# A change to a kernel

A Trainium2 kernel in raw Bass. Each change is traced through the code before it is run; then its result is given, and at the end why.

## The inputs

From the reference program:

~~~python
kernel_name = 'mk_macaron_d2_jaxref_r8_5182d2'
~~~

The reference program's inputs, by name, type and shape:

~~~text
L0_attn_hidden_states: float32 [2, 1024, 256]
L0_attn_Wq: float32 [256, 256]
L0_attn_Wk: float32 [256, 256]
L0_attn_Wv: float32 [256, 256]
L0_attn_Wo: float32 [256, 256]
L0_ffn_proj1: float32 [1024, 256]
L0_ffn_proj1_bias: float32 [1024]
L0_ffn_proj2: float32 [256, 1024]
L0_ffn_proj2_bias: float32 [256]
L0_ffn_gate_w: float32 [256, 8]
L1_attn_Wq: float32 [2048, 256]
L1_attn_Wk: float32 [512, 256]
L1_attn_Wv: float32 [512, 256]
L1_attn_Wo: float32 [256, 2048]
L1_attn_bo: float32 [256]
L1_ffn_W1: float32 [6, 1024, 256]
L1_ffn_B1: float32 [6, 1024]
L1_ffn_W2: float32 [6, 256, 1024]
L1_ffn_B2: float32 [6, 256]
L1_ffn_LN_G: float32 [5, 256]
L1_ffn_LN_B: float32 [5, 256]
~~~

## The kernel

This version passes the check below. Parts that the changes do not touch are left out, as marked.

~~~python
from contextlib import ExitStack
import concourse.bass as bass
import numpy as np
from concourse import mybir
from concourse.alu_op_type import AluOpType as ALU
PART = 128
BATCH, SEQ, DIM = 2, 1024, 256
TOKENS = BATCH * SEQ
HIDDEN = 1024
BLOCKS = 6
CHUNK = 512
CHUNKS = TOKENS // CHUNK
TILES = TOKENS // PART
TPC = CHUNK // PART
# ... lines 15 to 17 left out
HEADS = 16
# ... lines 19 to 21 left out
GROUP = 4
GROUPS = BATCH * HEADS // GROUP
QT = SEQ // PART
# ... lines 25 to 35 left out
HROW = PART // 2
# ... lines 37 to 39 left out
STACK = 3 * HD0
# ... lines 41 to 45 left out
def build(nc, a):
    f32, f32r, i32, bf16 = mybir.dt.float32, mybir.dt.float32r, mybir.dt.int32, mybir.dt.bfloat16
    ACT = mybir.ActivationFunctionType
    AX = mybir.AxisListType
    ctx = ExitStack()
    with ctx:
        def sb(name, shape, dt=f32, stack=ctx):
            return stack.enter_context(nc.sbuf_tensor(name, shape, dt))
        def sem(name):
            return ctx.enter_context(nc.semaphore(name))
# ... lines 56 to 65 left out
        rows = sb("rows", [PART, 1 + 2 * BLOCKS, DIM])
# ... lines 67 to 121 left out
        nmx = sb("nmx", [PART, 2, PART], f32, att)
# ... lines 123 to 133 left out
        QK = [(q_xb[:, :, :], k_xb[:, :, :]), xT_QK[0], (q_own[:, :, :], k_own[:, :, :]), xT_QK[1]]
        qk_dram = nc.dram_tensor("qk_dram", (2, DIM, 2, TOKENS), f32, kind="Internal").ap()
        ps = ctx.enter_context(nc.psum_tensor("ps", [PART, 8, CHUNK], f32))
# ... lines 137 to 183 left out
        t_ready = sem("t_ready")
        t_exp = sem("t_exp")
        ring_ready = sem("ring_ready")
        ring_high = sem("ring_high")
        ring_free = sem("ring_free")
# ... lines 189 to 209 left out
        qk_loaded = [sem(f"qk_loaded_{s}") for s in range(len(QK))]
        mx_loaded = [[sem(f"mx_loaded_{s}_{p}") for p in range(2)] for s in range(len(QK))]
# ... lines 212 to 259 left out
        def wait(e, semaphore, v):
            if positive(v):
                e.wait_ge(semaphore, v)
        def wait_apart(e, *waits):
            for _, v in waits:
# ... lines 265 to 267 left out
            for semaphore, v in waits:
                wait(e, semaphore, v)
        def pe_transpose_chunk(pe, s, banks=TPS):
            pe.wait_ge(xn_ready, s + 1)
            wait(pe, aff_done, s)
# ... lines 273 to 287 left out
        def pe_step(pe, p, at, prev):
            g, s, c, blk, par, kind = at
            opening = first_block(p, at)
            begin = p.k == 0 and c == 0
# ... lines 292 to 299 left out
            def mm1(j):
                wait(pe, gelu_done, HT * g + j + 1 - 4)
# ... lines 302 to 314 left out
            for j in range(HT):
                mm1(j)
                if opening and c == 0 and j == LAG:
                    pe.wait_ge(w_split, 4 * (p.n0 + 1))
                    if p.k == 1:
                        pe.wait_ge(ring_free, len(RING))
# ... lines 321 to 332 left out
        def pe_second(pe, at, j):
            g, s, c, blk, par, kind = at
            pe.wait_ge(low_done, HT * g + j + 1)
            for t in range(TPC):
                if j == 0 and t % 2 == 0:
                    wait(pe, y_free, 2 * g - 1 + t // 2)
                for n, (hp, wp) in enumerate(PARTS):
                    last = nc.tensor.matmul(
# ... lines 341 to 343 left out
                        skip_group_check=True)
# ... lines 345 to 352 left out
        def act_affine(act, s, c, row, banks=TPS):
# ... lines 354 to 363 left out
        def act_step(act, p, at, prev):
# ... lines 365 to 370 left out
            def high(j):
                act.wait_ge(gelu_done, HT * g + j + 1)
                wait(act, mm2_done, HT * g + j + 1 - 4)
# ... lines 374 to 390 left out
        def dve_take(dve, p, at):
            g, s, c, blk, par, kind = at
            tiles = bass.ds(c * TPC, TPC)
# ... lines 394 to 414 left out
        def dve_norm(dve, s, c, inner, xb_made, before, chunks=1, early=None, first=False):
# ... lines 416 to 424 left out
            tiles = TPC * chunks
            def src(t):
# ... lines 427 to 447 left out
            def apply(chunk):
                assert n[0] == NORM_LINKS
                if not early:
                    wait(dve, tr_ready, s + chunk)
                elif chunk:
                    dve.wait_ge(*early)
                if not isinstance(xb_made, int) or xb_made > 0:
                    wait(dve, xb_ready, xb_made + chunk)
# ... lines 456 to 472 left out
        def dve_step(dve, p, at, prev):
# ... lines 474 to 478 left out
            parts, late, opening = [], [], first_block(p, at)
            if opening and c < 2:
                if c == 0:
                    late_norm[:] = dve_first_norms(dve) if p.k == 0 else dve_late_norm(dve, p)
                late = late_norm[:-1] if c == 0 else late_norm[-1:]
            if prev is not None and prev[5] != "final":
                of = owner(p, prev)
# ... lines 486 to 526 left out
        def dve_early_norm(dve, p):
            if p.k == 1:
                return dve_norm(dve, 0, 0, False, 0, p.norms0 - 2, EARLY, (ring_ready, RING.index(("R", 0, 1)) + 1))
            turned = (misc_ready, uses(GROUPS - 1, "n", 1, 1) + 1)
# ... lines 531 to 549 left out
        def pool_xb(pool, s, c, blk, scaled):
            wait_apart(pool, (xn_ready, s + 1))
            tiles = bass.ds(c * TPC, TPC)
            def row(r):
# ... lines 554 to 626 left out
        def in_order(engine, heads, first=0, last=GROUP, closing=None):
            todo = []
            for h in heads:
                for word in ORDER[engine].split():
                    item = word.strip("'-0123456789")
# ... lines 632 to 663 left out
        def key_tile(m):
            qc, kt = (0, m) if m < 4 else (1, m - 4)
# ... lines 666 to 685 left out
        def opening_items(e, engine):
            p, at = phase(2), tail(phase(2))
            g, s, c = at[:3]
            if engine == "pe":
                def turned():
# ... lines 691 to 705 left out
        def closing_items(e, engine):
# ... lines 707 to 709 left out
            if engine == "dve":
                norm = dve_early_norm(e, p)
                def begin():
                    e.wait_ge(misc_free, A1_MISC * (GROUPS - 2))
# ... lines 714 to 717 left out
        def projection_bank(which, half, i1, h=0):
# ... lines 719 to 723 left out
        def a1_piece(part, which, h=0, k=0):
# ... lines 725 to 729 left out
        def pe_att(pe, i1):
            i, b, g = group_of(i1)
            def scores(h, qt):
                u, width = GROUP * i + h, (qt + 1) * PART
                wait(pe, exp_done, QT * u + BANK_USED[qt])
# ... lines 735 to 739 left out
                for bank in range((width + CHUNK - 1) // CHUNK):
                    n = min(CHUNK, width - bank * CHUNK)
                    dst = ps[:, base + bank, 0:n]
                    q, k = slice(qt * PART, (qt + 1) * PART), slice(bank * CHUNK, bank * CHUNK + n)
                    diagonal = bank == qt // 4
# ... lines 745 to 751 left out
            def transpose(h, m):
                u, (qc, kt, q0) = GROUP * i + h, key_tile(m)
                if kt == 0:
                    pe.wait_ge(exp_done, QT * u + 4 * qc + 4)
                wait(pe, pt_low, 12 * u + m - 1)
# ... lines 757 to 760 left out
            def product(h, m):
# ... lines 762 to 765 left out
                if kt == 0:
                    wait(pe, ctx_low, 2 * u + qc)
                cols = slice(q0 * PART, CHUNK)
                for n, (vp, pp) in enumerate(PARTS):
                    last = nc.tensor.matmul(ps[:, AV_PS, cols], v_sb[:, vp, kt, :], pT[:, pp, m % PT_SLOTS, cols],
                                            start=kt == 0 and n == 0, stop=kt == 3 + 4 * qc and n == 2)
                last.then_inc(av_done, 1)
            def project(which, h, half):
                pe.wait_ge(w1_split, 10 * i1 + A1_PIECE[which] + h + 1)
                pe.wait_ge(xT_ready, S_ATT[1] - (2 if isinstance(i1, int) and i1 == 0 else 0))
                if projection_bank(which, half, i1, h) != MISC_PS:
                    wait(pe, exp_done, QT * GROUP * i - 1)
                elif (which, h, half) in (("v", 0, 0), ("q", 0, 0)):
                    pe.wait_ge(misc_free, uses(i1, which, h, half) - 1)
                else:
                    wait(pe, misc_free, uses(i1, which, h, half))
                first = True
                for wp, xp in PARTS:
                    for k in range(KD):
                        last = nc.tensor.matmul(ps[:, projection_bank(which, half, i1, h), :], a1_piece(wp, which, h, k),
# ... lines 786 to 789 left out
            def transpose_early(h, n):
                c, k = n // KD, n % KD
                pe.wait_ge(xn_early, EARLY + c + 1)
                wait(pe, misc_free, uses(i1, "n", h, n))
                for t in range(TPC):
                    last = nc.tensor.transpose(ps[:, MISC_PS, t * PART:(t + 1) * PART],
                                               xn[:, t, k * PART:(k + 1) * PART], ident[:])
                last.then_inc(misc_ready, 1)
            def transpose_values(h, r):
                wait(pe, misc_free, uses(i1, "w", h, r))
                for t in range(TPC):
                    last = nc.tensor.transpose(ps[:, MISC_PS, t * PART:(t + 1) * PART],
                                               xTf[:, r, t * PART:(t + 1) * PART], ident[:])
                last.then_inc(misc_ready, 1)
            def out_tiles(t0, weight, done):
                for t in range(2):
                    for n, (cp, wp) in enumerate(PARTS):
                        last = nc.tensor.matmul(ps[:, MISC_PS, t * DIM:(t + 1) * DIM],
                                                ctxT[:, cp, (t0 + t) * PART:(t0 + t + 1) * PART], weight(wp),
                                                start=t == 0 and n == 0, stop=n == 2, skip_group_check=True)
# ... lines 810 to 815 left out
            return dict(s=scores, t=transpose, m=product, wo=head_output, w=transpose_values, n=transpose_early,
                        q=lambda h, half: project("q", h, half), k=lambda h, half: project("k", h, half),
                        v=lambda h, half: project("v", h, half))
        def act_att(act, i1):
            i, b, g = group_of(i1)
            def exp(h, qt):
                u = GROUP * i + h
                act.wait_ge(max_ready, QT * u + qt + 1)
                wait(act, pt_ready, 12 * (u - 1) + (12 if qt >= 4 else 4))
                nc.scalar.activation(p_rows(qt), score_view(qt), ACT.Exp,
                                     bias=negmax[:, h % 2, qt:qt + 1],
                                     accum_out=rowsum[:, h % 2, qt:qt + 1]).then_inc(exp_done, 1)
            def high(h, m):
                u, q0 = GROUP * i + h, key_tile(m)[2]
                act.wait_ge(pt_ready, 12 * u + m + 1)
                wait(act, av_done, 12 * u + m + 1 - PT_SLOTS)
                nc.scalar.activation(pT[:, 0, m % PT_SLOTS, q0 * PART:],
                                     ps[:, T_BANKS[m % 2], q0 * PART:],
                                     ACT.Copy).then_inc(pt_high, 1)
            def ctx_part(h, qc):
                u, cols = GROUP * i + h, slice(qc * CHUNK, (qc + 1) * CHUNK)
                act.wait_ge(av_done, 12 * u + 4 + 8 * qc)
                wait(act, misc_ready, uses(i1, "wo", h - 1, 2 * qc + 1) + 1)
                nc.scalar.activation(ctxT[:, 0, cols], ps[:, AV_PS, :], ACT.Copy).then_inc(ctx_high, 1)
            def projected(which, h, half):
                act.wait_ge(misc_ready, uses(i1, which, h, half) + 1)
                if which == "w":
                    wait(act, av_done, 12 * GROUP * i - 4 * (1 - half))
                    dst = v_sb[:, 0, 4 * half:4 * half + 4, :].rearrange("p t n -> p (t n)")
                else:
                    wait(act, s_ready, QT * (GROUP * i + h - (which == "q")))
                    dst = (k_sb if which == "k" else q_sb[:, h % 2])[:, 0, half * CHUNK:(half + 1) * CHUNK]
                src = ps[:, projection_bank(which, half, i1, h), :]
                nc.scalar.activation(dst, src, ACT.Copy).then_inc(misc_high, 1)
            def early(h, n):
                c, k = n // KD, n % KD
                act.wait_ge(misc_ready, uses(i1, "n", h, n) + 1)
                nc.scalar.activation(xT[:, 0, k, c * CHUNK:(c + 1) * CHUNK], ps[:, MISC_PS, :], ACT.Copy)\
# ... lines 854 to 857 left out
        def dve_att(dve, i1):
            i, b, g = group_of(i1)
            def maximum(h, qt):
                dve.wait_ge(s_ready, QT * (GROUP * i + h) + qt + 1)
                nc.vector.tensor_reduce(negmax[:, h % 2, qt:qt + 1], score_view(qt), AX.X, ALU.max,
                                        negate=True).then_inc(max_ready, 1)
            def inverse(h, qt):
                dve.wait_ge(exp_done, QT * (GROUP * i + h) + qt + 1)
                nc.vector.reciprocal(rowinv[:, h % 2, qt:qt + 1], rowsum[:, h % 2, qt:qt + 1])\
                    .then_inc(inv_ready, 1)
            def low(h, m):
                q0 = key_tile(m)[2]
                dve.wait_ge(pt_high, 12 * (GROUP * i + h) + m + 1)
                nc.vector.tensor_tensor(pT[:, 1, m % PT_SLOTS, q0 * PART:],
                                        ps[:, T_BANKS[m % 2], q0 * PART:],
                                        pT[:, 0, m % PT_SLOTS, q0 * PART:].bitcast(f32),
                                        ALU.subtract).then_inc(pt_low, 1)
            def ctx_part(h, qc):
                u, cols = GROUP * i + h, slice(qc * CHUNK, (qc + 1) * CHUNK)
                dve.wait_ge(ctx_high, 2 * u + qc + 1)
                nc.vector.tensor_tensor(ctxT[:, 1, cols], ps[:, AV_PS, :],
                                        ctxT[:, 0, cols].bitcast(f32), ALU.subtract).then_inc(ctx_low, 1)
            def projected(which, h, half):
                dve.wait_ge(misc_high, A1_HIGHS * i1 + HIGHS[which_group(i1)][which, h, half] + 1)
                cols = slice(half * CHUNK, (half + 1) * CHUNK)
                whole, rest = (v_sb[:, part, 4 * half:4 * half + 4, :].rearrange("p t n -> p (t n)") if which == "w"
                               else (k_sb if which == "k" else q_sb[:, h % 2])[:, part, cols] for part in (0, 1))
                src = ps[:, projection_bank(which, half, i1, h), :]
                nc.vector.tensor_tensor(rest, src, whole.bitcast(f32), ALU.subtract).then_inc(misc_free, 1)
            def take_values(h, half):
                dve.wait_ge(misc_ready, uses(i1, "v", h, half) + 1)
                nc.vector.tensor_copy(xTf[:, half, :], ps[:, projection_bank("v", half, i1), :]).then_inc(misc_free, 1)
            def add_head(h, r):
                dve.wait_ge(misc_ready, uses(i1, "wo", h, r) + 1)
                dve.wait_ge(inv_ready, QT * (GROUP * i + h) + 2 * r + 2)
                if h == 0 and r == 0:
                    dve.wait_ge(bo_added, CHUNKS)
                for t in range(2):
                    dst = x[:, bass.ds(b * QT + 2 * r + t, 1), :].rearrange("p o e -> p (o e)")
                    last = nc.vector.scalar_tensor_tensor(dst, ps[:, MISC_PS, t * DIM:(t + 1) * DIM],
                                                          rowinv[:, h % 2, 2 * r + t:2 * r + t + 1], dst,
                                                          ALU.mult, ALU.add)
                last.then_inc(misc_free, 1)
            def early(h, n):
                c, k = n // KD, n % KD
                cols = slice(c * CHUNK, (c + 1) * CHUNK)
                dve.wait_ge(misc_high, A1_HIGHS * i1 + HIGHS[which_group(i1)]["n", h, n] + 1)
                nc.vector.tensor_tensor(xT[:, 1, k, cols], ps[:, MISC_PS, :], xT[:, 0, k, cols].bitcast(f32),
# ... lines 906 to 909 left out
        def last_use(piece):
            return max(n + 1 for uses_ in USES for (which, h, _), n in uses_.items()
                       if which not in "wn" and piece == A1_PIECE["o" if which == "wo" else which] + h)
        a1_raw = wraw_flat.rearrange("p (n e) -> p n e", e=DIM)
        def pool_split_a1(pool, i, first, pieces=range(10)):
            wait_apart(pool, (w1_loaded, 16 * (i + 1)))
            for piece in pieces:
                tile, at = (w_kvq, piece) if piece < 6 else (w_o1, piece - 6)
                cols = slice(at * DIM, (at + 1) * DIM)
# ... lines 919 to 924 left out
        PIECES = [(chunk, qk, half) for chunks, halves in (((0, 1), (0,)), ((0, 1), (1,)), ((2, 3), (0, 1)))
                  for chunk in chunks for half in halves for qk in range(2)]
        N_PIECES = len(PIECES)
        V_FROM, U_FROM = 6, 10
        def a0_split(piece):
            if piece == 3:
                return w_o, slice(0, KD * DIM), slice(V_W + KD * DIM, A0_W)
            cols = (slice(V_W, V_W + KD * DIM), slice(0, 2 * KD * DIM), slice(2 * KD * DIM, V_W))[piece]
# ... lines 933 to 938 left out
        def act_split_a0(act, piece):
            act.wait_ge(a_loaded, 16)
            tile, to, of = a0_split(piece)
            nc.scalar.activation(tile[:, 0, to], xb_flat[:, of], ACT.Copy).then_inc(a_high, 1)
        def dve_split_a0(dve, piece):
            tile, to, of = a0_split(piece)
            dve.wait_ge(a_high, piece + 1)
            nc.vector.tensor_tensor(tile[:, 1, to], xb_flat[:, of], tile[:, 0, to].bitcast(f32), ALU.subtract)\
                .then_inc(a_low, 1)
        def pool_rope_a0(pool):
# ... lines 949 to 955 left out
            for n in range(N_PIECES):
# ... lines 957 to 962 left out
                if n == 0:
                    pool.wait_ge(a_low, 4)
                    ones(QK[0])
                if n == 1:
                    nc.gpsimd.memset(nmx[:], 0.0).then_inc(v_ones, 1)
# ... lines 968 to 973 left out
                if n == V_FROM + 4:
                    pool.wait_ge(proj_ready, 16)
                    pool.wait_ge(v_ready, QT // 2)
                    ones(QK[1])
            pool.wait_ge(proj_ready, 2 * N_PIECES)
            pool.wait_ge(v_ready, TILES // 2)
            for buffer in QK[2:]:
                ones(buffer)
        def sp_project_a0(sp, load):
            def load_heads(g, rows=range(3)):
                if g >= 4 and rows[0] == 0:
                    sp.wait_ge(t_ready, T_GROUP * (g - 3))
                b, first = g // GROUP, g % GROUP * GROUP
                for a in range(2):
                    for qk, parts in enumerate(((0, 0, 1), (0, 1, 0))):
                        for r in rows:
                            row, part = a * HROW + r * HD0, parts[r]
                            sp.dma_start(QK[g % 4][qk][row:row + HD0, :, :].bitcast(f32),
                                         qk_dram[qk, first * HD0:(first + GROUP) * HD0, part, b * SEQ:(b + 1) * SEQ]
                                         .rearrange("(p a d) n -> a d p n", p=2, a=2)[a]).then_inc(qk_loaded[g % 4], 16)
            def load_maxima(g):
                sp.wait_ge(ring_free, RING.index(("N", g)) + 1)
                for h in range(GROUP):
                    for part in range(2):
                        row = h % 2 * HROW + STACK + part
                        sp.dma_start(QK[g % 4][0][row:row + 1, h // 2, :].rearrange("o (t n) -> o t n", n=PART)
                                     .bitcast(f32),
                                     nmT[h * QT:(h + 1) * QT, g % 2, part, :].bitcast(f32))\
                            .then_inc(mx_loaded[g % 4][h // 2], 16)
# ... lines 1003 to 1014 left out
                    sp.wait_ge(k_ones, 2)
                for g, first in enumerate((4, V_FROM + 4)):
                    if first <= n < first + 3:
                        load_heads(g, range(n - first, n - first + 1))
            for g in range(GROUPS):
                if g:
                    load_maxima(g)
                if g == 2:
                    for stored in rope_stored:
                        sp.wait_ge(stored, 16 * N_PIECES // 2)
                if g == 0:
                    sp.wait_ge(k_ones, 3)
                if g == 1:
                    sp.wait_ge(k_ones, 4)
                if g < GROUPS - 2:
                    load_heads(g + 2)
                if g == GROUPS - 3:
                    sp.wait_ge(t_ready, T_GROUP * 5)
                    load(1, 0, xb_raw)
        TILE_STEPS = [(0, kt) for kt in range(4)] + [(1, kt) for kt in (0, 5, 1, 6, 2, 7, 3, 4)]
        ROW_STEPS = [[(4, 0)], None, [(5, 0)], [(6, 0)], [(3, 0)], [(2, 0)], [(1, 0), (5, 1)], None,
# ... lines 1036 to 1041 stand in the diff
            todo, last_t = [], T_GROUP * GROUPS
# ... lines 1043 to 1049 stand in the diff
                    todo.append(("N", g - 1))
            todo.append(("S",))
            norm = {n: (n,) for n in range(6)}
            beside = 0
            def rows_once():
                nonlocal beside
                if beside < T_GROUP + AHEAD:
                    rows_of(beside)
                    beside += 1
            for n in range(N_PIECES):
                for swap in range(2):
                    todo.append(("Q", n, swap))
                    if n >= U_FROM:
                        rows_once()
                    todo.append(("P", n, swap))
                    if n >= U_FROM:
                        rows_once()
                if value_pair(n) is not None:
                    todo.append(("V", value_pair(n)))
                if n >= U_FROM:
                    rows_once()
                todo += [("L", k) for k in norm.get(n, ())]
                if n == V_FROM + 1:
                    todo.append(("G",))
            for j in range(beside, T_GROUP + AHEAD):
                rows_of(j)
            late, steps = {}, last_t // 2
# ... lines 1077 to 1113 stand in the diff
                if word[0] in todo:
                    todo[word[0]](*word[1:])
        def tile_step(s):
            qc, kt = TILE_STEPS[s]
            q0 = max(0, kt - 4 * qc) * PART
            return qc, kt, q0, CHUNK - q0, kt >= 4 * qc
        def row_step(u):
            qt, kc = ROW_STEPS[u][0]
            return min(CHUNK, (qt + 1) * PART - kc * CHUNK), kc == qt // 4
        def ring_bank(item):
            n = RING.index(item)
            return n, ps[:, RING_PS[n % 3], :]
        def pe_attend_a0(pe):
            def ring(item):
                n, bank = ring_bank(item)
                wait(pe, ring_free, n - 2)
                return bank
            def causal(a, dst, turned, part, first=None):
                rows64 = slice(a * HROW, (a + 1) * HROW)
                at = (2 * turned + part) * PART
                return nc.tensor.matmul(dst[:, part * HROW:(part + 1) * HROW], steps_b[rows64, at:at + PART],
                                        steps_b[rows64, 4 * PART:4 * PART + HROW], start=first is True,
                                        stop=part == 1 and first is None, skip_group_check=first is not None)
# ... lines 1137 to 1139 left out
            def piece_terms(n, swap, terms):
                token, seq, qk, half, slot = rope_piece(n)
                at = ((2 * qk + swap) * KD) * DIM + half * PART
                for wp, xp, k in terms:
                    last = nc.tensor.matmul(ps[:, 2 * slot + swap, :],
                                            w_qkv[:, wp, at + k * DIM:at + k * DIM + PART],
                                            xT[:, xp, k, bass.ds(token, CHUNK)], start=(wp, xp, k) == (1, 0, 0),
                                            stop=(wp, xp, k) == (0, 0, KD - 1), skip_group_check=True)
                return last
            TERMS = [(wp, xp, k) for wp, xp in PARTS for k in range(KD)]
            def piece_begin(n, swap):
                pe.wait_ge(a_low, rope_piece(n)[2] + 2)
                pe.wait_ge(xT_ready, S_ATT[0] - (2 if n < 8 else 1 if n < 12 else 0))
                if n >= 2:
                    pe.wait_ge(rope_taken, n - 1)
                piece_terms(n, swap, TERMS[:3])
            def piece(n, swap):
                piece_terms(n, swap, TERMS[3:]).then_inc(proj_ready, 1)
            def values(m):
                if m == 0:
                    pe.wait_ge(aff_done, S_ATT[0] - 1)
                pe.wait_ge(xT_ready, S_ATT[0] - (1 if m < 6 else 0))
                wait(pe, v_taken, m)
                first = True
                for t in range(2):
                    for wp, xp in PARTS:
                        for k in range(KD):
                            tok = slice((2 * m + t) * PART, (2 * m + t + 1) * PART)
                            last = nc.tensor.matmul(ps[:, AV0_PS, t * DIM:(t + 1) * DIM], xT[:, xp, k, tok],
                                                    w_qkv[:, wp, V_W + k * DIM:V_W + (k + 1) * DIM], start=first,
# ... lines 1170 to 1223 stand in the diff
                pe.wait_ge(t_exp, 2 * step + 2)
                if (g, s) == (0, 0):
                    pe.wait_ge(v_taken, TILES // 2)
                    pe.wait_ge(v_ones, 5)
                if kt == 0:
                    wait(pe, ctx_taken, 2 * g + qc)
                for h in range(GROUP):
                    mine = slice(32 * h, 32 * h + 32)
                    at = (g % GROUP * GROUP + h) * VW
                    last = nc.tensor.matmul(ps[mine, AV0_PS, q0:q0 + width],
                                            V_F[g // GROUP][:, kt, at:at + 32],
                                            PT0[step % P_STEPS][:, h, 0:width], start=kt == 0,
                                            stop=(qc, kt) in ((0, 3), TILE_STEPS[-1]), skip_group_check=True)
                last.then_inc(av0_done, 1)
            def turn_maxima(g):
                dst = ring(("N", g))
                pe.wait_ge(max_joined, g + 1)
                nc.tensor.transpose(dst[:, 0:PART], nmx[:, g % 2, :], ident[:]).then_inc(ring_ready, 1)
            def turn_context(g, qc):
                dst = ring(("C", g, qc))
                pe.wait_ge(ctx_taken, 2 * g + qc + 1)
                for t in range(TPC):
                    last = nc.tensor.transpose(dst[:, t * PART:(t + 1) * PART],
                                               ctx_raw[:, qc, t * PART:(t + 1) * PART], ident[:])
                last.then_inc(ring_ready, 1)
            def turn_back(b, k, half):
                dst = ring(("E", b, k, half))
                pe.wait_ge(ring_free, RING.index(("C", GROUP * b + GROUP - 1, 1)) + 1)
                for t in range(TPC):
                    last = nc.tensor.transpose(dst[:, t * PART:(t + 1) * PART],
                                               ctx_n[:, TPC * half + t, k * PART:(k + 1) * PART], ident[:])
                last.then_inc(ring_ready, 1)
            def output(b, r):
                dst = ring(("O", b, r))
                pe.wait_ge(ring_free, RING.index(("E", b, 1, 1)) + 1)
                pe.wait_ge(a_low, 4)
                first = True
                for t in range(2):
                    tok = slice((2 * r + t) * PART, (2 * r + t + 1) * PART)
                    for cp, wp in PARTS:
                        for k in range(KD):
                            last = nc.tensor.matmul(dst[:, t * DIM:(t + 1) * DIM], ctxT0[:, cp, k, tok],
                                                    w_o[:, wp, k * DIM:(k + 1) * DIM], start=first,
                                                    stop=(cp, wp) == (0, 0) and k == KD - 1, skip_group_check=True)
                            first = False
                last.then_inc(ring_ready, 1)
            def turn_early(c, k):
                dst = ring(("R", c, k))
                pe.wait_ge(xn_early, c + 1)
                for t in range(TPC):
                    last = nc.tensor.transpose(dst[:, t * PART:(t + 1) * PART], xn[:, t, k * PART:(k + 1) * PART],
                                               ident[:])
                last.then_inc(ring_ready, 1)
# ... lines 1277 to 1285 stand in the diff
                                     ps[:, 2 * p:2 * p + 2, 0:width], ACT.Exp).then_inc(t_exp, 1)
            def take_context(g, qc):
                act.wait_ge(av0_done, len(TILE_STEPS) * g + 8 * qc + 4)
                if (g, qc) == (0, 0):
                    for stored in rope_stored:
                        act.wait_ge(stored, 16 * N_PIECES // 2)
                if g:
                    act.wait_ge(ring_ready, RING.index(("C", g - 1, qc)) + 1)
                nc.scalar.activation(ctx_raw[:, qc, :], ps[:, AV0_PS, :], ACT.Copy).then_inc(ctx_taken, 1)
            def high_maxima(g):
                n, src = ring_bank(("N", g))
                act.wait_ge(ring_ready, n + 1)
                if g >= 2:
                    for loaded in mx_loaded[(g - 2) % 4]:
                        act.wait_ge(loaded, 64 * ((g - 2) // 4 + 1))
                nc.scalar.activation(nmT[:, g % 2, 0, :], src[0:GROUP * QT, 0:PART], ACT.Copy).then_inc(ring_high, 1)
            def high_context(b, k, half):
                n, src = ring_bank(("E", b, k, half))
                act.wait_ge(ring_ready, n + 1)
                if b:
                    act.wait_ge(ring_ready, RING.index(("O", b - 1, 3)) + 1)
                nc.scalar.activation(ctxT0[:, 0, k, half * CHUNK:(half + 1) * CHUNK], src, ACT.Copy)\
                    .then_inc(ring_high, 1)
            def values(m):
                act.wait_ge(v_ready, m + 1)
                at = 2 * m % QT
                nc.scalar.activation(
                    V_F[2 * m // QT][:, at:at + 2, 0:HEADS * VW].rearrange("p t (h d) -> p t h d", h=HEADS)[:, :, :, 0:HD0],
                    ps[:, AV0_PS, :].rearrange("p (t h d) -> p t h d", t=2, h=HEADS), ACT.Copy).then_inc(v_taken, 1)
            def piece(n, swap):
                slot = n % 2
                if not swap:
                    return
                act.wait_ge(rope_sum, n + 1)
                if n >= 2:
                    act.wait_ge(rope_stored[slot], 16 * (n // 2))
                nc.scalar.activation(rope_hl[:, 0, slot, :], rope[:, 2, slot, :], ACT.Copy)\
                    .then_inc(rope_high, 1)
            def high_early(c, k):
                n, src = ring_bank(("R", c, k))
                act.wait_ge(ring_ready, n + 1)
                nc.scalar.activation(xT[:, 0, k, c * CHUNK:(c + 1) * CHUNK], src, ACT.Copy).then_inc(ring_high, 1)
            run_a0(dict(R=high_early, H=lambda q: entry_high(act, phase(1), (q,)),
# ... lines 1329 to 1347 stand in the diff
                             .rearrange("p (h t) -> p h t", t=QT)[:, :, 4:QT] for c in range(2))
                nc.vector.tensor_tensor(low, low, high, ALU.min).then_inc(max_joined, 1)
            def low_maxima(g):
                _, src = ring_bank(("N", g))
                dve.wait_ge(ring_high, BY_BOTH.index(("N", g)) + 1)
                nc.vector.tensor_tensor(nmT[:, g % 2, 1, :], src[0:GROUP * QT, 0:PART],
                                        nmT[:, g % 2, 0, :].bitcast(f32), ALU.subtract).then_inc(ring_free, 1)
            def normalise(g, qc):
                n, src = ring_bank(("C", g, qc))
                src = src.rearrange("p (t h d) -> p t h d", t=TPC, h=GROUP)
                dve.wait_ge(ring_ready, n + 1)
                if (g, qc) != (0, 0):
                    dve.wait_ge(ring_free, RING.index(("C", g - 1 + qc, 1 - qc)) + 1)
                nc.vector.reciprocal(rec[:], src[:, :, :, HD0:HD0 + 1].rearrange("p t h o -> p t (h o)"))\
                    .then_inc(rec_ready, 1)
                dve.wait_ge(rec_ready, 2 * g + qc + 1)
                at = g % GROUP * GROUP * HD0
                for t in range(TPC):
                    last = nc.vector.tensor_tensor(
                        ctx_n[:, TPC * qc + t, at:at + GROUP * HD0].rearrange("p (h d) -> p h d", h=GROUP),
                        src[:, t, :, 0:HD0], rec[:, t, :].unsqueeze(2).broadcast_to([PART, GROUP, HD0]), ALU.mult)
                last.then_inc(ring_free, 1)
            def low_context(b, k, half):
                _, src = ring_bank(("E", b, k, half))
                cols = slice(half * CHUNK, (half + 1) * CHUNK)
                dve.wait_ge(ring_high, BY_BOTH.index(("E", b, k, half)) + 1)
                nc.vector.tensor_tensor(ctxT0[:, 1, k, cols], src, ctxT0[:, 0, k, cols].bitcast(f32), ALU.subtract)\
                    .then_inc(ring_free, 1)
            def output(b, r):
                n, src = ring_bank(("O", b, r))
                dst = x[:, b * QT + 2 * r:b * QT + 2 * r + 2, :]
                dve.wait_ge(ring_ready, n + 1)
                nc.vector.tensor_tensor(dst, src.rearrange("p (t e) -> p t e", t=2), dst, ALU.add)\
                    .then_inc(ring_free, 1)
            early = dve_early_norm(dve, phase(1))
            def begin_next(part):
                if part == 0:
                    dve.wait_ge(ring_free, RING.index(("O", 0, 3)) + 1)
                early[part]()
            def low_early(c, k):
                _, src = ring_bank(("R", c, k))
                dve.wait_ge(ring_high, BY_BOTH.index(("R", c, k)) + 1)
                cols = slice(c * CHUNK, (c + 1) * CHUNK)
                nc.vector.tensor_tensor(xT[:, 1, k, cols], src, xT[:, 0, k, cols].bitcast(f32), ALU.subtract)\
                    .then_inc(ring_free, 1)
            p, at = phase(0), tail(phase(0))
            norm = dve_norm(dve, at[1], at[2], False, 0, at[1] - p.s0 + p.norms0)
            def piece(n, term):
# ... lines 1396 to 1399 left out
                nc.vector.tensor_tensor(rope[:, term, slot, :], ps[:, 2 * slot + term, :],
# ... lines 1401 to 1409 left out
            run_a0(dict(Y=begin_next, R=low_early, S=lambda: dve_take(dve, p, at), P=piece, L=lambda k: norm[k](),
                        G=lambda: dve_low_input(dve, at[1], at[2]), U=rows, J=join_maxima, N=low_maxima, C=normalise, E=low_context, O=output))
        steps_raw = rb[:, 1:TPC, :].rearrange("p t e -> p (t e)")[:, 0:STEPS]
        ATT_END = {0: (ring_free, len(RING)), 1: (misc_free, A1_MISC * GROUPS + 2 * EARLY)}
# ... lines 1414 to 1421 left out
        def _(sp):
            def load_x(c):
                tiles = slice(c * TPC, (c + 1) * TPC)
                sp.dma_start(x[:, tiles, :], a["x"].rearrange("(t p) e -> p t e", p=PART)[:, tiles, :])\
# ... lines 1426 to 1437 left out
            sp.dma_start(rows[:], a["rows"].partition_broadcast(PART)).then_inc(rows_loaded, 16)
# ... lines 1439 to 1441 left out
            sp.dma_start(steps_raw, a["steps"]).then_inc(lnb_loaded, 16)
# ... lines 1443 to 1448 left out
            for k in range(PHASES):
# ... lines 1450 to 1456 left out
                if k == 3:
# ... lines 1458 to 1460 left out
                    with sp.Fori(1, GROUPS) as i:
# ... lines 1462 to 1464 left out
                if k == 3:
                    sp.wait_ge(w1_split, 10 * GROUPS)
                    load(p.n0, p.tab)
                if k == 1:
                    sp.wait_ge(av0_done, len(TILE_STEPS) * GROUPS)
                    load(p.n0 + 1, 1)
                if p.l1:
                    with sp.Fori(1, p.blocks) as blk:
# ... lines 1473 to 1479 left out
        def _(pool):
# ... lines 1481 to 1489 left out
            nc.gpsimd.tensor_tensor(rows[:, B2_1 + 1:B2_1 + BLOCKS, :], rows[:, B2_1 + 1:B2_1 + BLOCKS, :],
                                    lnb[:], ALU.add).then_inc(rows_ready, 1)
            pool.wait_ge(rows_ready, 1)
            for k in range(PHASES):
# ... lines 1494 to 1496 left out
                if k == 3:
                    pool.wait_ge(mm2_done, HT * (p.g0 - CHUNKS))
                    pool_split_a1(pool, 0, True, range(6))
                    for c in range(CHUNKS):
# ... lines 1501 to 1504 left out
                        tiles = slice(c * TPC, (c + 1) * TPC)
                        nc.gpsimd.tensor_tensor(x[:, tiles, :], x[:, tiles, :], rows[:, BO:BO + 1, :]
                                                .broadcast_to([PART, TPC, DIM]), ALU.add).then_inc(bo_added, 1)
                if k == 3:
                    with pool.Fori(1, GROUPS) as i:
# ... lines 1510 to 1521 left out
        def _(act):
            act.wait_ge(tab_ready, 1)
            nc.scalar.activation(rowsum[:, 0, 0:KD], gT[:, 0:KD], ACT.Gelu)
            for k in range(PHASES):
# ... lines 1526 to 1529 left out
                if k == 3:
                    attention(act, "act", act_att)
                    act.wait_ge(av_done, 12 * GROUP * GROUPS)
# ... lines 1533 to 1540 left out
        def _(dve):
# ... lines 1542 to 1554 left out
        def _(pe):
# ... lines 1556 to 1567 left out
def rotation():
# ... lines 1569 to 1573 left out
    one = np.stack([np.tile(v, (PART // HD0, 1)) for v in (cos, sin)], axis=1)
    return np.concatenate([one * f(HD0 ** -0.5), one], axis=1).astype(f)
def layout(d):
    f = np.float32
    def columns(v):
        return np.ascontiguousarray(v.reshape(-1, PART).T)
    def ffn(w1, w2):
        one = w1.T.reshape(KD, PART, HIDDEN).transpose(1, 0, 2).reshape(PART, -1)
        two = w2.T.reshape(HT, PART, DIM).transpose(1, 0, 2).reshape(PART, -1)
        return np.concatenate([one, two], axis=1)
    def heads(w, swap=False):
        if swap:
            w = w.reshape(HEADS, 2, HD0 // 2, DIM)[:, ::-1].reshape(DIM, DIM)
        return w.T.reshape(KD, PART, DIM).transpose(1, 0, 2).reshape(PART, -1)
    wq, wk, wv, wo = (d[f"L0_attn_{n}"] for n in ("Wq", "Wk", "Wv", "Wo"))
    w_a0 = np.concatenate([heads(wq), heads(wq, True), heads(wk), heads(wk, True), heads(wv), heads(wo)], axis=1)
    row, col, half = np.arange(PART)[:, None] % HROW, np.arange(PART)[None], PART // 2
    steps = np.concatenate([col < row, col < row + half, col > row, col > row + half,
                            MASKED * (col[:, :half] == row)], axis=1).astype(f)
    def columns_of(w):
        return w.T.reshape(KD, PART, HD1).transpose(1, 0, 2).reshape(PART, -1)
    wq1, wk1, wv1, wo1 = (d[f"L1_attn_{n}"] for n in ("Wq", "Wk", "Wv", "Wo"))
    groups = []
    for n in range(KV1):
        rows = slice(n * HD1, (n + 1) * HD1)
        mine = [slice((GROUP * n + h) * HD1, (GROUP * n + h + 1) * HD1) for h in range(GROUP)]
        groups.append(np.concatenate([columns_of(wk1[rows]), columns_of(wv1[rows])]
                                     + [columns_of(wq1[r]) for r in mine] + [wo1[:, r].T for r in mine], axis=1))
    w_a1 = np.stack(groups * BATCH)
    return {
        "w_a0": w_a0, "steps": steps, "w_a1": w_a1, "rot": rotation(), "mask": np.triu(np.full((PART, PART), MASKED, f), 1),
# ... lines 1605 to 1608 left out
        "rows": np.concatenate([d["L0_ffn_proj2_bias"][None], d["L1_attn_bo"][None], d["L1_ffn_B2"],
# ... lines 1610 to 1625 left out
~~~

## The check

Each version is built for the chip and then run in the instruction-level simulator with its race detector on. The run must end, and the outputs must be finite and agree with the reference within bounds. A version can fail by a data race, a semaphore race, a deadlock, NaN or inf, wrong values, a read of memory that it has not written, or a refusal by the build. The simulator fills memory that was never written with NaN and refuses most reads of bytes that still belong to an earlier tile.

## Change 1, to the kernel above

~~~diff
--- before.py
+++ after.py
@@ -1036,6 +1036,9 @@
                      [(7, 0)], [(6, 1)], [(7, 1)], [(0, 0), (4, 1)]]
         T_GROUP = 2 * len(TILE_STEPS)
         AHEAD, AV_LAG = 8, 1
+        ORDER_A0 = ("TTUTTUAUU TTUTTA TUTTTUUAU TTTTUU "
+                    "TTTUUTACA TUTTTUUAUU TTUTTC TUUTAUTT "
+                    "TTUUAUUTT TTUUUUATUTNU TTTTUUAUUA TTTTUUAUU ").replace(" ", "")
         RING_PS = (4, 5, 7)
         AV0_PS = 6
         def plan_a0():
@@ -1043,7 +1046,7 @@
             def rows_of(j):
                 g, (u, p) = j // T_GROUP, divmod(j % T_GROUP, 2)
                 if ROW_STEPS[u]:
-                    todo.append(("U", g, u, p))
+                    todo.extend(("U", g, u, p, a) for a in range(2))
                 if j % T_GROUP == T_GROUP - 1:
                     todo.append(("J", g))
                 if g and j % T_GROUP == 1:
@@ -1077,37 +1080,56 @@
             begin = {0: [("Y", 0)], 1: [("Y", 1)], 2: [("Y", 2), ("H", 0)], 3: [("Y", 3), ("H", 1)],
                      4: [("Y", 4), ("H", 2)], 5: [("Y", 5), ("H", 3)], 6: [("R", 0, 0), ("R", 0, 1)],
                      8: [("Y", 6)], 10: [("R", 1, 0), ("R", 1, 1)]}
-            def rows_beside(i, half):
-                j = T_GROUP + AHEAD + 2 * i + half
-                if j < last_t:
-                    rows_of(j)
-                elif j == last_t + 1:
-                    todo.append(("N", GROUPS - 1))
-            for i in range(steps + AV_LAG):
-                todo += begin.get(i - (GROUPS - 1) * len(TILE_STEPS), [])
-                if i < steps:
-                    todo += [("T", i // len(TILE_STEPS), i % len(TILE_STEPS), p) for p in range(2)]
-                rows_beside(i, 0)
-                if i >= AV_LAG:
-                    g, s = divmod(i - AV_LAG, len(TILE_STEPS))
-                    todo.append(("A", g, s))
-                    qc, kt = TILE_STEPS[s]
-                    if (qc, kt) in ((0, 3), TILE_STEPS[-1]):
-                        todo.append(("X", g, qc))
-                        late.setdefault(i + 1, []).append(("C", g, qc))
-                        if qc and g % GROUP == GROUP - 1:
-                            b = g // GROUP
-                            for n in range(4):
-                                late.setdefault(i + 2 + n // 2, []).append(("E", b, n // 2, n % 2))
-                                late.setdefault(i + 4 + n // 2, []).append(("O", b, n))
-                rows_beside(i, 1)
-                todo += late.pop(i, [])
+            halves = [(u, p, a) for u in range(len(ROW_STEPS)) if ROW_STEPS[u] for p in range(2) for a in range(2)]
+            tile, product, turned, behind, lagging = 0, 0, 1, AV_LAG, []
+            def weigh():
+                nonlocal product
+                g, s = divmod(product, len(TILE_STEPS))
+                qc, kt = TILE_STEPS[s]
+                product += 1
+                todo.append(("A", g, s))
+                if (qc, kt) in ((0, 3), TILE_STEPS[-1]):
+                    todo.append(("X", g, qc))
+                    lagging.append(("C", g, qc))
+            def context():
+                _, g, qc = lagging.pop(0)
+                todo.append(("C", g, qc))
+                i, b = (tile - 1) // 4 if tile < 2 * last_t else steps, g // GROUP
+                for n in range(4 if qc and g % GROUP == GROUP - 1 else 0):
+                    late.setdefault(i + 1 + n // 2, []).append(("E", b, n // 2, n % 2))
+                    late.setdefault(i + 3 + n // 2, []).append(("O", b, n))
+            row = sum(word[0] == "U" for word in todo)
+            for letter in ORDER_A0 * GROUPS:
+                if letter == "T":
+                    i, (p, a) = tile // 4, divmod(tile % 4, 2)
+                    if tile % 4 == 0:
+                        todo += late.pop(i - 1, [])
+                        todo += begin.get(i - (GROUPS - 1) * len(TILE_STEPS), [])
+                    todo.append(("T", i // len(TILE_STEPS), i % len(TILE_STEPS), p, a))
+                    tile += 1
+                elif letter == "U" and row < len(halves) * GROUPS:
+                    todo.append(("U", row // len(halves), *halves[row % len(halves)]))
+                    row += 1
+                    if row % len(halves) == 0:
+                        todo.append(("J", row // len(halves) - 1))
+                elif letter == "N" and turned < GROUPS:
+                    todo.append(("N", turned))
+                    turned += 1
+                elif letter == "A" and behind:
+                    behind -= 1
+                elif letter == "A":
+                    weigh()
+                elif letter == "C" and lagging:
+                    context()
+            while product < steps:
+                weigh()
+            while lagging:
+                context()
             for i in sorted(late):
                 todo += late[i]
             return todo
         PLAN = plan_a0()
-        RING = [item for word in PLAN if word[0] in "UNCEOR"
-                for item in ([(*word, a) for a in range(2)] if word[0] == "U" else [word])]
+        RING = [word for word in PLAN if word[0] in "UNCEOR"]
         BY_BOTH = [item for item in RING if item[0] in "NER"]
         def run_a0(todo):
             for word in PLAN:
@@ -1170,54 +1192,50 @@
                                                     stop=(wp, xp) == (0, 0) and k == KD - 1, skip_group_check=True)
                             first = False
                 last.then_inc(v_ready, 1)
-            def rows(g, u, p):
+            def rows(g, u, p, a):
                 width, diagonal = row_step(u)
-                if (g, u, p) == (0, 0, 0):
+                if (g, u, p, a) == (0, 0, 0, 0):
                     pe.wait_ge(aff_done, S_ATT[0])
-                if (u, p) == (0, 0):
+                if (u, p, a) == (0, 0, 0):
                     pe.wait_ge(qk_loaded[g % 4], 192 * (g // 4 + 1))
-                dst = [ring(("U", g, u, p, a)) for a in range(2)]
-                last = [None, None]
+                dst = ring(("U", g, u, p, a))
                 blocks = ROW_STEPS[u]
                 together = len(blocks) > 1
+                stack = slice(a * HROW, a * HROW + STACK)
                 def masks(n):
                     for part in range(2 if diagonal else 0):
-                        for a in range(2):
-                            last[a] = causal(a, dst[a][:, (n + 1) * width - PART:(n + 1) * width], 0, part,
-                                             n == 0 and part == 0 if together else None)
+                        last = causal(a, dst[:, (n + 1) * width - PART:(n + 1) * width], 0, part,
+                                      n == 0 and part == 0 if together else None)
+                    return last
                 if together:
                     for n in range(len(blocks)):
                         masks(n)
                 for n, (qt, kc) in enumerate(blocks):
-                    for a in range(2):
-                        stack = slice(a * HROW, a * HROW + STACK)
-                        last[a] = nc.tensor.matmul(dst[a][:, n * width:(n + 1) * width],
-                                                   QK[g % 4][0][stack, p, qt * PART:(qt + 1) * PART],
-                                                   QK[g % 4][1][stack, p, kc * CHUNK:kc * CHUNK + width],
-                                                   start=not together, stop=together or not diagonal,
-                                                   skip_group_check=together)
-                if not together:
-                    masks(0)
-                for a in range(2):
-                    last[a].then_inc(ring_ready, 1)
-            def tiles(g, s, p):
+                    last = nc.tensor.matmul(dst[:, n * width:(n + 1) * width],
+                                            QK[g % 4][0][stack, p, qt * PART:(qt + 1) * PART],
+                                            QK[g % 4][1][stack, p, kc * CHUNK:kc * CHUNK + width],
+                                            start=not together, stop=together or not diagonal,
+                                            skip_group_check=together)
+                if diagonal and not together:
+                    last = masks(0)
+                last.then_inc(ring_ready, 1)
+            def tiles(g, s, p, a):
                 qc, kt, q0, width, diagonal = tile_step(s)
                 i = T_GROUP * g + 2 * s + p
-                if (g, s, p) == (0, 0, 0):
+                if (g, s, p, a) == (0, 0, 0, 0):
                     pe.wait_ge(rope_taken, N_PIECES)
-                if s == 0:
-                    pe.wait_ge(mx_loaded[g % 4][p], 64 * (g // 4 + 1))
-                wait(pe, t_exp, i - 1)
-                dst = [ps[:, 2 * p + a, 0:width] for a in range(2)]
-                for a in range(2):
-                    stack = slice(a * HROW, a * HROW + STACK + 2)
-                    last = nc.tensor.matmul(dst[a], QK[g % 4][1][stack, p, kt * PART:(kt + 1) * PART],
-                                            QK[g % 4][0][stack, p, qc * CHUNK + q0:(qc + 1) * CHUNK],
-                                            start=True, stop=not diagonal)
+                if a == 0:
+                    if s == 0:
+                        pe.wait_ge(mx_loaded[g % 4][p], 64 * (g // 4 + 1))
+                    wait(pe, t_exp, i - 1)
+                dst, stack = ps[:, 2 * p + a, 0:width], slice(a * HROW, a * HROW + STACK + 2)
+                last = nc.tensor.matmul(dst, QK[g % 4][1][stack, p, kt * PART:(kt + 1) * PART],
+                                        QK[g % 4][0][stack, p, qc * CHUNK + q0:(qc + 1) * CHUNK],
+                                        start=True, stop=not diagonal)
                 for part in range(2 if diagonal else 0):
-                    for a in range(2):
-                        last = causal(a, dst[a], 1, part)
-                last.then_inc(t_ready, 1)
+                    last = causal(a, dst, 1, part)
+                if a == 1:
+                    last.then_inc(t_ready, 1)
             def weighted(g, s):
                 qc, kt, q0, width, _ = tile_step(s)
                 step = len(TILE_STEPS) * g + s
@@ -1277,9 +1295,11 @@
             run_a0(dict(R=turn_early, S=second_tail, Q=piece_begin, P=piece, V=values, G=lambda: pe_transpose_chunk(pe, tail(phase(0))[1], YPS),
                         U=rows, T=tiles, A=weighted, N=turn_maxima, C=turn_context, E=turn_back, O=output))
         def act_attend_a0(act):
-            def tiles(g, s, p):
+            def tiles(g, s, p, a):
                 width = tile_step(s)[3]
                 step = len(TILE_STEPS) * g + s
+                if a == 0:
+                    return
                 act.wait_ge(t_ready, 2 * step + p + 1)
                 wait(act, av0_done, step - P_STEPS + 1)
                 nc.scalar.activation(PT0[step % P_STEPS][:, 2 * p:2 * p + 2, 0:width],
@@ -1329,19 +1349,18 @@
                         P=piece, V=values, G=lambda: act_affine(act, tail(phase(0))[1], CHUNKS - 1, 0, YPS),
                         T=tiles, X=take_context, N=high_maxima, E=high_context))
         def dve_attend_a0(dve):
-            def rows(g, u, p):
+            def rows(g, u, p, a):
                 (qt, kc), blocks, (width, _) = ROW_STEPS[u][0], len(ROW_STEPS[u]), row_step(u)
-                if (g, u, p) == (0, 0, 0):
+                if (g, u, p, a) == (0, 0, 0, 0):
                     dve.wait_ge(v_ones, 1)
-                for a in range(2):
-                    n, src = ring_bank(("U", g, u, p, a))
-                    at = (GROUP * kc + 2 * p + a) * QT + qt
-                    dve.wait_ge(ring_ready, n + 1)
-                    to, of = nmx[:, g % 2, at:at + 1], src[:, 0:width]
-                    if blocks == 2:
-                        to = nmx[:, g % 2, at:at + GROUP * QT + 5:GROUP * QT + 4]
-                        of = src[:, 0:2 * width].rearrange("p (n w) -> p n w", n=2)
-                    nc.vector.tensor_reduce(to, of, AX.X, ALU.max, negate=True).then_inc(ring_free, 1)
+                n, src = ring_bank(("U", g, u, p, a))
+                at = (GROUP * kc + 2 * p + a) * QT + qt
+                dve.wait_ge(ring_ready, n + 1)
+                to, of = nmx[:, g % 2, at:at + 1], src[:, 0:width]
+                if blocks == 2:
+                    to = nmx[:, g % 2, at:at + GROUP * QT + 5:GROUP * QT + 4]
+                    of = src[:, 0:2 * width].rearrange("p (n w) -> p n w", n=2)
+                nc.vector.tensor_reduce(to, of, AX.X, ALU.max, negate=True).then_inc(ring_free, 1)
             def join_maxima(g):
                 dve.wait_ge(ring_free, RING.index(("U", g, len(ROW_STEPS) - 1, 1, 1)) + 1)
                 low, high = (nmx[:, g % 2, c * GROUP * QT:(c + 1) * GROUP * QT]
~~~

### Trace

**Step 1, the hunks in order.**
- Hunk 1 adds `ORDER_A0`, a letter string.
- Hunk 2 makes `rows_of` emit one U word per `a`.
- Hunk 3 replaces the planner's main loop. `RING` now takes words directly.
- Hunk 4 makes PE `rows` and `tiles` work per half `a`. This touches ring banks 4, 5, 7, score banks 0 to 3, `ring_ready`, `t_ready`, `t_exp`, `mx_loaded` and `qk_loaded`.
- Hunk 5 makes ACT `tiles` return for `a == 0`.
- Hunk 6 makes DVE `rows` handle one half, touching `nmx` and `ring_free`.

**Step 2, letter counts.** The twelve segments of `ORDER_A0` each hold four T, so 48 per group, which is 12 steps × 2 × 2. U by segment: 4,1,4,2,2,4,2,3,4,6,4,4 = 40. `ROW_STEPS` has 12 entries, two of them None, so `halves` has 10 × 4 = 40. A: 1,1,1,0,2,1,0,1,1,1,2,1 = 12. There are two C and one N. Over 8 groups T gives 384 words, equal to `2 * last_t`, with 96 steps.

**Step 3, the handover from the opening.** `rows_of(j)` runs for j below 32. Group 0 gives 40 halves and J 0. Group 1, j = 24 to 31, covers u = 0, 2, 3, giving 12 more, with N 0 at j = 25. So `row` is 52, and `halves[12]` is u = 4, which is what j = 32 would have given. `turned` starts at 1. Nothing is skipped or repeated. The last U comes at row 320 = 52 + 268, the 28th U of pass 6, where J 7 is appended.

**Step 4, is J before N?** In pass 0, row 80 is reached at U 28, so J 1 follows it. N stands after 31 U, in segment 10. `turn_maxima` waits `max_joined, g + 1`, which DVE supplies from the earlier J. Three U of group g+1 lie between J g and N g, but they write the other half of `nmx[:, g % 2]`. Group g+2 first writes the same half in pass g, while N g is in pass g-1 (N 0 in the opening). DVE's `wait_ge(ring_ready, n + 1)` covers that earlier transpose, because PE matmuls end in program order.

**Step 5, heads and maxima from SP.** Rows of group g+2 begin at U 29 of pass g, before N g+1. SP issues `load_heads(g + 2)` in iteration g, before `load_maxima(g + 1)`. It needs N g (pass g-1) and, from group 4, `t_ready` at 24(g-1), meaning tiles through group g-2. For g = 2, load 4 waits for 24, and group 0's tiles ended in pass 0. For g = 5, load 7 waits for 96. No wait points at a later word. Tiles of group g need `load_maxima(g)`, fed by N g one pass earlier.

**Step 6, does `t_ready` keep its count?** It rises only at `a == 1`, so once per (g, s, p), 24 per group. ACT waits `2 * step + p + 1` and returns for `a == 0`, so it performs one exp per pair. Its read covers both banks 2p and 2p+1. The a = 0 matmuls precede on PE, and the Trainium skill's TensorE page says matmuls finish in program order, so one increment on the last is sound.

**Step 7, can the a = 1 half overwrite a bank still being read?** The wait `wait(pe, t_exp, i - 1)` stands only at a = 0. It frees both banks of pair p, and a = 1 follows later on the same queue. Waits on `rope_taken` and `mx_loaded` carry over likewise.

**Step 8, PSUM flags and row tiles.** For `together`, the first mask has `start` true and clears the bank. Later masks and both products follow without it. With [(1,0),(5,1)], width is 256 and two blocks fill 512 columns. For a plain diagonal block the product starts and `last = masks(0)` closes. `masks` is never called for a non-diagonal block, so its `last` is bound: both paired entries have kc == qt // 4. The PSUM page warns of two row tiles writing one bank. Here each half has its own bank, 2p+a or ring n % 3, and ring reuse waits `ring_free` at n-2.

**Step 9, products against P slots.** The first A is dropped by `behind`. Products issued before step 4 (segment 5) number 2; before step 7, 5; before step 9, 7; before step 10, 8. PE's tile of step s needs exp of s-1, which needs `av0_done` ≥ s - P_STEPS. The lag is at most 2, so P_STEPS of 2 or more is enough. The line that sets `P_STEPS` is left out; the earlier plan would already work with 1. A later reach is wanted here, so this is a residual doubt. Every product's own exp is issued ahead of it: A2 in segment 2 follows all tiles of step 1 and weighs step 0.

**Step 10, C and X.** In pass 0, segment 5, "ACA": A gives product 2, C finds `lagging` empty and is skipped, and the next A gives product 3 with X(0,0). Segment 7's C then takes C(0,0). Product 11 falls at A1 of pass 1, giving X(0,1), and segment 5 of pass 1 takes C(0,1). X(1,0) follows in that segment and waits for C(0,0), already past. X(1,1) in pass 2 waits for C(0,1). `ctx_taken` for the next kt = 0 product always comes from an earlier X. The tail loop issues product 95, X(7,1), then C(7,1).

**Step 11, E, O, R and Y.** C(3,1) comes with tile = 212, so i = 52. E words land in late[53] and [54], O in [55] and [56], popped one step on. For C(7,1), tile is 384, so i = 96 and the sorted tail emits the keys 97 to 100. `begin` keys 0 to 10 map to steps 84 to 94, all visited. Y 0's O(0,3) is long past. R(0,1) precedes Y 6, as the early-norm wait needs.

**Step 12, ring cycles through ACT.** After N at index n, the U at n+3 needs N freed. ACT reaches N after exp of step 9, needing `av0_done` 10 - P_STEPS; 8 products are already issued, so two slots suffice again. E words give the same bound.

**Step 13, names and joins.** `RING.index(("U", g, 11, 1, 1))` exists as a five-part word. DVE's U, N, C, E, O and R words free in `RING` order. All handlers for U and T take four arguments. `a` and `p` become locals of `plan_a0` without disturbing the printed uses there.

**Step 14, forecast.** No fault stands. The riskiest new access is the a = 1 score matmul placed apart from its pair; `wait(pe, t_exp, i - 1)` at a = 0 closes it. The unseen `P_STEPS` leaves a small chance of deadlock. The version is expected to pass.

Verdict before the run: it passes the check (chance of passing: 89 in 100).

### Result

The version passed the check. It also gave the right result on a Trainium2 chip.

## Why change 1 passed

A near version deadlocked:

~~~text
DeadlockException: Deadlock detected!
simulate(): machine quiescent with 43 timeline(s) still parked — deadlock:
  core 0 I-13984: parked on SemWait { wait: SyncWait { sync_type: semaphore, id: 153, ant_name: Some("max_joined"), wait_mode: sem_ge_imm, wait_value: Some(5), wait_reg: None }, receive_overhead_ns: 29 }
  core 0 I-1710: parked on SemWait { wait: SyncWait { sync_type: semaphore, id: 150, ant_name: Some("ring_ready"), wait_mode: sem_ge_imm, wait_value: Some(211), wait_reg: None }, receive_overhead_ns: 4 }
[cut]
~~~

From that version to this one:

~~~diff
--- before.py
+++ after.py
@@ -1037,5 +1037,5 @@
         T_GROUP = 2 * len(TILE_STEPS)
         AHEAD, AV_LAG = 8, 1
-        ORDER_A0 = ("TTUTTUAUU TTUTTA TUTTTUUAU TTTTU "
+        ORDER_A0 = ("TTUTTUAUU TTUTTA TUTTTUUAU TTTTUU "
                     "TTTUUTACA TUTTTUUAUU TTUTTC TUUTAUTT "
                     "TTUUAUUTT TTUUUUATUTNU TTTTUUAUUA TTTTUUAUU ").replace(" ", "")
@@ -1086,5 +1086,5 @@
                 nonlocal product
                 g, s = divmod(product, len(TILE_STEPS))
-                i, (qc, kt) = product + AV_LAG, TILE_STEPS[s]
+                qc, kt = TILE_STEPS[s]
                 product += 1
                 todo.append(("A", g, s))
@@ -1092,9 +1092,11 @@
                     todo.append(("X", g, qc))
                     lagging.append(("C", g, qc))
-                    if qc and g % GROUP == GROUP - 1:
-                        b = g // GROUP
-                        for n in range(4):
-                            late.setdefault(i + 2 + n // 2, []).append(("E", b, n // 2, n % 2))
-                            late.setdefault(i + 4 + n // 2, []).append(("O", b, n))
+            def context():
+                _, g, qc = lagging.pop(0)
+                todo.append(("C", g, qc))
+                i, b = (tile - 1) // 4 if tile < 2 * last_t else steps, g // GROUP
+                for n in range(4 if qc and g % GROUP == GROUP - 1 else 0):
+                    late.setdefault(i + 1 + n // 2, []).append(("E", b, n // 2, n % 2))
+                    late.setdefault(i + 3 + n // 2, []).append(("O", b, n))
             row = sum(word[0] == "U" for word in todo)
             for letter in ORDER_A0 * GROUPS:
@@ -1119,8 +1121,9 @@
                     weigh()
                 elif letter == "C" and lagging:
-                    todo.append(lagging.pop(0))
+                    context()
             while product < steps:
                 weigh()
-            todo += lagging
+            while lagging:
+                context()
             for i in sorted(late):
                 todo += late[i]
~~~

The easiest place to break is the order of each J word and its N word. PE's `turn_maxima` waits `max_joined, g + 1`, and the N word's position is fixed in `ORDER_A0`, while J follows the U count (`row % len(halves) == 0`).

The string holds 40 U per pass, 31 of them before N, and `halves` has 40 entries. The opening issues 52 halves. So N(k+1) in pass k, counted from 0, stands after 83 + 40k halves, and J(k+1) needs 80 + 40k. The margin stays three through pass 5; in pass 6 the halves run out at 320, which is just what J 7 needs, and J 7 still precedes N 7. The segment `TTTTUU` keeps it so.

The near version has `TTTTU`: 39 per pass, 30 before N, so 82 + 39k. This falls short first at k = 3, with 199 halves where 200 are needed. N 4 then precedes the last U of group 4 in every queue's order. PE parks on `max_joined` 5, and DVE cannot reach J 4 before that U.

Before N 4 the ring holds 199 U, four N and seven C, so N 4 has index 210. The wait on `ring_ready` 211 is therefore for its transpose, likely ACT's `high_maxima`. The rule comes from the code; the message's two values agree with it.

The trace in hindsight. The forecast was right. Steps 2 to 4 decided it: 40 U against 40 halves, 52 at the handover, and J 1 at U 28 before N after U 31.

Step 2 is false in two entries: "U by segment: 4,1,4,2,2,4,2,3,4,6,4,4". The sixth segment, `TUTTTUUAUU`, has five U, and the seventh, `TTUTTC`, has one. The two errors cancel, so the total of 40 stands.

Step 4 counted only pass 0; with steps 2 and 3 the same order holds in later passes. Its "Three U of group g+1 lie between J g and N g" is true only for g from 1 to 6: in the opening four lie between J 0 and N 0, and none lie between J 7 and N 7. The order of J and N is not affected.

Steps 9 and 12 rested on the left-out `P_STEPS`. They need at least two slots, and the pass settles that doubt for this plan.

To carry over. When a hand-written order string is repeated per group, count its letters against the items of one group and follow the surplus through every pass to each consumer's fixed place. One missing letter can exhaust the margin only several passes later.
